# A change to a kernel

A Trainium2 kernel in raw Bass. Each change is traced through the code before it is run; then its result is given, and at the end why.

## The inputs

The reference program's inputs, by name, type and shape:

~~~text
x: float32 [3125, 256]
src: int32 [50000]
dst: int32 [50000]
L0_gnn_W1: float32 [256, 512]
L0_gnn_b1: float32 [512]
L0_gnn_W2: float32 [512, 512]
L0_gnn_b2: float32 [512]
L0_gnn_W3: float32 [512, 512]
L0_gnn_b3: float32 [512]
L0_gnn_Wfc: float32 [512, 256]
L0_gnn_bfc: float32 [256]
L0_ffn_gate_w: float32 [256, 8]
L0_ffn_gate_b: float32 [8]
L0_ffn_w1: float32 [8, 256, 1024]
L0_ffn_b1: float32 [8, 1024]
L0_ffn_w2: float32 [8, 1024, 256]
L0_ffn_b2: float32 [8, 256]
~~~

## The kernel

This version passes the check below. Parts that the changes do not touch are left out, as marked.

~~~python
from contextlib import ExitStack
import numpy as np
import concourse.bass as bass
from concourse import mybir
F32 = mybir.dt.float32
F32R = mybir.dt.float32r
F16 = mybir.dt.float16
I32 = mybir.dt.int32
U32 = mybir.dt.uint32
ALU = mybir.AluOpType
ACT = mybir.ActivationFunctionType
AX = mybir.AxisListType
RMAX = bass.bass_isa.ReduceOp.max
P = 128
N = 3125
D = 256
H = 512
NT = -(-N // P)
assert NT % 2 == 1
NP = NT * P
LAST = N - (NT - 1) * P
WD = 16
NW = NP // WD
WPT = P // WD
SQ = P // WD
SC = -(-N // SQ)
ETB = 4
ET = ETB * P
ET_USED = 392
assert ET_USED * P >= 50000
NOWHERE = 4095
GT = 3
THIRD, THIRD_BITS = 171, 9
assert all(n * THIRD >> THIRD_BITS == n // GT for n in range(ET))
RING = 4
WBUF = 4
STAGE = WPT
ROUND = float(3 << 22)
KF = (D // P, H // P, H // P)
CH = 7
CS = [c * N // CH for c in range(CH + 1)]
CUTS = (0, 2, 8, NT)
NPIECE = len(CUTS) - 1
LT = 2
SAVE_LAG = 6
NG = -(-NT // LT)
GN = LT * P
NE = 8
F = 1024
FM = F // P
C = -(-5 * N // (4 * NE))
CE = C + C % 2
SLOTS = NE * C
ROW = D + 2
ST = -(-C // P)
FMAX = float(np.finfo(np.float32).max)
def build(nc, io):
    E = io["src"].shape[0]
    EFULL = E // P
    EREST = E - EFULL * P
    with ExitStack() as ctx:
        def sb(name, shape, dt):
            return ctx.enter_context(nc.sbuf_tensor(name, shape, dt))
        def sem(name):
            return ctx.enter_context(nc.semaphore(name))
        t = {}
        at_at = -(-nc.sbuf_base // 32) * 32
        t["AT"] = sb("AT", [P, NT, NP], F16)
        work_at = -(-nc.sbuf_base // 32) * 32
        t["work"] = sb("work", [P, 13312], F32)
        def over_work(name, word, shape):
            return nc.alloc_sbuf_tensor_at(name, [P] + shape, F32R, offset=work_at + 4 * word)
        t["w_parts"] = [over_work(name, n * 4 * H, [4, H]) for n, name in enumerate(("w_hi", "w_lo"))]
        t["agg_parts"] = [[over_work(f"agg_{name}_{slot}", word + n * 4 * P, [4, P])
                           for n, name in enumerate(("hi", "lo"))] for slot, word in enumerate((12288, 4608, 8704))]
        t["ident"] = sb("ident", [P, P], F32)
        t["ident16"] = sb("ident16", [P, P], F16)
        for name, shape, dt in (
            ("stats", [P, NT, 6], F32), ("mean_var", [P, NT, 2], F32), ("rstd", [P, NT], F32),
            ("dinv", [P, NT], F32), ("logits", [P, NT, NE], F32), ("scale", [P, 3, 2], F32),
            ("stats2", [P, NT, 6], F32), ("mean_var2", [P, NT, 2], F32), ("var2", [P, NT], F32),
# ... lines 82 to 91 left out
        t["h_dram"] = nc.dram_tensor("h_dram", (H // P, P, NT, P), F32).ap()
        t["agg_dram"] = nc.dram_tensor("agg_dram", (H // P, P, N), F32).ap()
        t["rows_dram"] = nc.dram_tensor("rows_dram", (N, 2 * D), F32).ap()
        t["slots_out"] = nc.dram_tensor("slots_out", (SLOTS, D), F32).ap()
# ... lines 96 to 137 left out
def adjacency(nc, io, t, E, EFULL, EREST):
    with ExitStack() as ctx:
        def sb(name, shape, dt):
            return ctx.enter_context(nc.sbuf_tensor(name, shape, dt))
        def sem(name):
            return ctx.enter_context(nc.semaphore(name))
        AT, work, ident, ident16 = t["AT"], t["work"], t["ident"], t["ident16"]
        stats, mean_var, rstd, dinv = t["stats"], t["mean_var"], t["rstd"], t["dinv"]
        words = [0]
        def area(n):
            words[0] += n
            assert words[0] <= 13312
            return work[:, words[0] - n:words[0]]
# ... lines 151 to 153 left out
        low_of, key_of = area(ET), area(ET)
        stage = area(STAGE * 200).bitcast(F16).rearrange("p (r c) -> p r c", r=STAGE)
        x_tile = area(D)
# ... lines 157 to 171 left out
        reach = prep_f[:, o:o + 2 * NW * ETB].rearrange("p (w b) -> p w b", b=ETB)
        o += 2 * NW * ETB
        reach_1 = prep_f[:, o:o + 2 * NW]
        reach_all = prep_f[:, o + 2 * NW:o + 4 * NW]
        lo_f = prep_f[:, o + 4 * NW:o + 5 * NW]
        n_f = prep_f[:, o + 5 * NW:o + 6 * NW]
        ranges = sb("ranges", [P, NW + WPT, 2], I32)
        one16 = sb("one16", [P, 2], F16)
        zero16 = sb("zero16", [P, 32], F16)
        deg = sb("deg", [P, NT], F32)
# ... lines 182 to 185 left out
        win_ps = ctx.enter_context(nc.psum_tensor("win_ps", [P, WBUF, 512], F32))
        prep_ps = ctx.enter_context(nc.psum_tensor("prep_ps", [P, 2, 512], F32))
        deg_ps = ctx.enter_context(nc.psum_tensor("deg_ps", [P, 512], F32))
        edges_blank, edges_in = sem("edges_blank"), sem("edges_in")
        x_in, stats_set = sem("x_in"), sem("stats_set")
        pool_step, consts_set = sem("pool_step"), sem("consts_set")
        dve_step = sem("dve_step")
        keys_set, turned, reach_set, ranges_set = sem("keys_set"), sem("turned"), sem("reach_set"), sem("ranges_set")
        based, hots_ready, more_ready, more_free = sem("based"), sem("hots_ready"), sem("more_ready"), sem("more_free")
        win_ready, win_out = sem("win_ready"), sem("win_out")
        rows_landed = [sem(f"rows_landed_{q}") for q in range(STAGE)]
        diag_set, deg_added = sem("diag_set"), sem("deg_added")
        roots_set = sem("roots_set")
        block = ctx.enter_context(nc.Block())
        @block.sync
        def _(sp):
            sp.wait_ge(edges_blank, 2)
            for name, ints in (("dst", dst_i), ("src", src_i)):
                full = EFULL // P * P
                sp.dma_start(ints[:, 0:full].rearrange("p (b e) -> p b e", e=P),
                             io[name][0:full * P].rearrange("(b p e) -> p b e", p=P, e=P)).then_inc(edges_in, 16)
                sp.dma_start(ints[0:EFULL - full, full:full + P],
                             io[name][full * P:EFULL * P].rearrange("(p e) -> p e", e=P)).then_inc(edges_in, 16)
                sp.dma_start(ints[EFULL - full:EFULL - full + 1, full:full + EREST],
                             io[name][EFULL * P:E].rearrange("(p e) -> p e", p=1)).then_inc(edges_in, 16)
            sp.dma_start(x_tile, io["x"][0:P, :]).then_inc(x_in, 16)
            sp.wait_ge(consts_set, 10)
            for d in range(NT):
                if d + 1 < NT:
                    sp.wait_ge(stats_set, d + 1)
                    rows = min(P, N - (d + 1) * P)
                    sp.dma_start(x_tile[0:rows, :], io["x"][(d + 1) * P:(d + 1) * P + rows, :]).then_inc(x_in, 16)
                for q in range(WPT):
                    sp.wait_ge(win_out, d * WPT + q + 1)
                    sp.dma_start(AT[q * WD:(q + 1) * WD, d, 0:SQ * SC].rearrange("p (k s) -> p k s", k=SQ),
                                 stage[:, q, 0:SC]).then_inc(rows_landed[q], 16)
        @block.gpsimd
        def _(pool):
            pool.memset(dst_i[:, 3 * P:4 * P], NOWHERE).then_inc(edges_blank, 1)
            pool.memset(src_i[:, 3 * P:4 * P], NOWHERE).then_inc(edges_blank, 1)
            pool.memset(ident[:, :], 0.0).then_inc(pool_step, 1)
            pool.wait_ge(pool_step, 1)
            pool.affine_select(out=ident[:, :], in_=ident[:, :], compare_op=ALU.not_equal, fill=1.0, base=0,
                               pattern=[[-1, P]], channel_multiplier=1).then_inc(pool_step, 1)
            pool.wait_ge(pool_step, 2)
            pool.tensor_copy(ident16[:, :], ident[:, :]).then_inc(consts_set, 1)
            pool.iota(win_lo, [[P, NW]], base=0, channel_multiplier=0,
                      allow_small_or_imprecise_dtypes=True).then_inc(consts_set, 1)
            pool.iota(win_hi, [[P, NW]], base=P - 1, channel_multiplier=0,
                      allow_small_or_imprecise_dtypes=True).then_inc(consts_set, 1)
            pool.iota(tile_no[:, 0:4], [[P, ETB]], base=1, channel_multiplier=1,
                      allow_small_or_imprecise_dtypes=True).then_inc(consts_set, 1)
            pool.iota(tile_no[:, 4:8], [[-P, ETB]], base=ET, channel_multiplier=-1,
                      allow_small_or_imprecise_dtypes=True).then_inc(consts_set, 1)
            pool.iota(iota_row, [[1, 400]], base=0, channel_multiplier=0,
                      allow_small_or_imprecise_dtypes=True).then_inc(consts_set, 1)
            pool.memset(ranges[:, NW:NW + WPT, :], 1).then_inc(consts_set, 1)
            pool.memset(one16[:, :], 1.0).then_inc(consts_set, 1)
            pool.memset(zero16[:, :], 0.0).then_inc(consts_set, 1)
            pool.wait_ge(reach_set, 1)
            pool.partition_all_reduce(reach_all, reach_1, P, RMAX).then_inc(reach_set, 1)
            pool.wait_ge(ranges_set, 4)
            pool.memset(AT[:, :, SQ * SC:NP], 0.0).then_inc(consts_set, 1)
            pool.wait_ge(consts_set, 10)
            for d in range(NT):
                for q in range(WPT):
                    pool.wait_ge(rows_landed[q], 16 * (d + 1))
                pool.tensor_tensor(AT[:, d, d * P:(d + 1) * P], AT[:, d, d * P:(d + 1) * P], ident16[:, :],
                                   ALU.add).then_inc(diag_set, 1)
        @block.vector
        def _(dve):
            done = [0]
            def then(ins):
                done[0] += 1
                ins.then_inc(dve_step, 1)
                dve.wait_ge(dve_step, done[0])
            dve.wait_ge(edges_in, 96)
            then(dve.tensor_scalar(q_f, src_i, 1.0 / SC, 0.5 / SC - 0.5, ALU.mult, ALU.add))
            then(dve.tensor_scalar(q_f, q_f, ROUND, None, ALU.add))
            then(dve.tensor_scalar(q_f, q_f, -ROUND, None, ALU.add))
            dve.scalar_tensor_tensor(out=low_f, in0=q_f, scalar=-float(SC), in1=src_i, op0=ALU.mult,
                                     op1=ALU.add).then_inc(keys_set, 1)
            dve.scalar_tensor_tensor(out=key_f, in0=dst_i, scalar=float(SQ), in1=q_f, op0=ALU.mult,
                                     op1=ALU.add).then_inc(keys_set, 1)
            dve.wait_ge(keys_set, 2)
            keys = key_f.rearrange("p (b e) -> p b e", b=ETB)
            then(dve.tensor_reduce(kmin, keys, AX.X, ALU.min))
            then(dve.tensor_reduce(kmax, keys, AX.X, ALU.max))
            dve.wait_ge(consts_set, 9)
            for b in range(ETB):
                dve.tensor_scalar(to_hi[:, :, b], win_hi, kmin[:, b:b + 1], tile_no[:, b:b + 1], ALU.is_ge, ALU.mult)
                then(dve.tensor_scalar(from_lo[:, :, b], win_hi, kmin[:, b:b + 1], tile_no[:, 4 + b:5 + b],
                                       ALU.is_ge, ALU.mult))
                dve.scalar_tensor_tensor(out=reach[:, 0:NW, b], in0=win_lo, scalar=kmax[:, b:b + 1],
                                         in1=to_hi[:, :, b], op0=ALU.is_le, op1=ALU.mult)
                then(dve.scalar_tensor_tensor(out=reach[:, NW:2 * NW, b], in0=win_lo, scalar=kmax[:, b:b + 1],
                                              in1=from_lo[:, :, b], op0=ALU.is_le, op1=ALU.mult))
            dve.tensor_reduce(reach_1, reach, AX.X, ALU.max).then_inc(reach_set, 1)
            dve.wait_ge(turned, 1)
            dve.tensor_copy(low_of, prep_ps[:, 0, :]).then_inc(ranges_set, 1)
            dve.wait_ge(turned, 2)
            dve.tensor_scalar(key_of, prep_ps[:, 1, :], float(WPT * P), None, ALU.add).then_inc(ranges_set, 1)
            dve.wait_ge(reach_set, 2)
            then(dve.tensor_scalar(lo_f, reach_all[:, NW:2 * NW], -1.0, float(ET), ALU.mult, ALU.add))
            then(dve.tensor_tensor(n_f, reach_all[:, 0:NW], lo_f, ALU.subtract))
            then(dve.tensor_scalar(n_f, n_f, 1.0, float(GT - 1), ALU.max, ALU.add))
            then(dve.tensor_scalar(n_i, n_f, float(THIRD), None, ALU.mult))
            dve.tensor_scalar(ranges[:, 0:NW, 0], n_i, THIRD_BITS, None,
                              ALU.logical_shift_right).then_inc(ranges_set, 1)
            dve.tensor_scalar(ranges[:, 0:NW, 1], lo_f, float(ET - GT), None, ALU.min).then_inc(ranges_set, 1)
            dve.wait_ge(ranges_set, 4)
            more = dve.alloc_register("dve_more")
            tile = dve.alloc_register("dve_edge_tile")
            range_regs = [dve.alloc_register(f"dve_range_{n}") for n in range(2 * WPT)]
            dve.reg_mov(more, 0)
            last_n, last_lo = dve.alloc_register("dve_last_n"), dve.alloc_register("dve_last_lo")
            def hots(ring, q, first):
                for g in range(GT):
                    dve.tensor_scalar(src_hots[:, ring, g, 0:SC], iota_row[:, 0:SC], low_of[:, bass.ds(first + g, 1)],
                                      None, ALU.is_equal)
                    last = dve.tensor_scalar(dst_hots[:, ring, g, :], iota_row[:, 0:P],
                                             key_of[:, bass.ds(first + g, 1)], float(-q * P), ALU.subtract,
                                             ALU.is_equal)
                return last
            def load_ranges(d):
                dve.load(range_regs, ranges[0:1, bass.ds(d * WPT, WPT), :].rearrange("p w r -> p (w r)"))
            def block(d, q, n, lo):
                n = dve.snap(n, min_val=1, max_val=ET // GT + 1)
                first = dve.snap(lo, min_val=0, max_val=ET - GT)
                dve.wait_ge(win_ready, d * WPT + (q + 1))
                hots(q % RING, q, first).then_inc(hots_ready, 1)
                with dve.If(n > 1):
                    dve.reg_mov(tile, lo)
                    with dve.Fori(1, n):
                        dve.reg_add(tile, tile, GT)
                        c = dve.snap(more, min_val=0, max_val=NW * (ET // GT + 1))
                        dve.wait_ge(more_free, c + 1)
                        hots(RING, q, dve.snap(tile, min_val=GT, max_val=ET - GT)).then_inc(more_ready, 1)
                        dve.reg_add(more, more, 1)
            dve.sem_inc(more_ready, 1)
            dve.sem_inc(hots_ready, 1)
            dve.load(range_regs, ranges[0:1, 0:WPT, :].rearrange("p w r -> p (w r)"))
            with dve.Fori(0, NT) as d:
                dve.wait_ge(x_in, d * 16 + 16)
                dve.bn_stats(stats[:, bass.ds(d, 1), :].rearrange("p a s -> p (a s)"), x_tile).then_inc(stats_set, 1)
                dve.wait_ge(hots_ready, d * WPT + 1)
                dve.wait_ge(more_ready, dve.snap(more, min_val=0, max_val=NW * (ET // GT + 1)) + 1)
                dve.tensor_scalar(key_of[:, 0:ET_USED], key_of[:, 0:ET_USED], -float(WPT * P), None,
                                  ALU.add).then_inc(based, 1)
                dve.wait_ge(based, d + 1)
                for q in range(WPT - 1):
                    block(d, q, range_regs[2 * q], range_regs[2 * q + 1])
                dve.reg_mov(last_n, range_regs[2 * WPT - 2])
                dve.reg_mov(last_lo, range_regs[2 * WPT - 1])
                load_ranges(d + 1)
                block(d, WPT - 1, last_n, last_lo)
            dve.wait_ge(stats_set, NT)
            for tile in range(NT):
                last = dve.bn_aggr(mean_var[:, tile, :], stats[:, tile, :])
            then(last)
            dve.tensor_scalar(var[:, :], mean_var[:, :, 1], 1e-5, None, ALU.add).then_inc(roots_set, 1)
            dve.wait_ge(deg_added, 1)
            dve.tensor_copy(deg[:, :], deg_ps[:, 0:NT]).then_inc(roots_set, 1)
            dve.wait_ge(roots_set, 4)
            for value, r in ((var, rstd), (deg, dinv)):
                then(dve.reciprocal(r[:, :], (vroot if r is rstd else root)[:, :]))
                then(dve.tensor_tensor(newton[:, :], r[:, :], r[:, :], ALU.mult))
                then(dve.scalar_tensor_tensor(out=newton[:, :], in0=newton[:, :], scalar=-0.5, in1=value[:, :],
                                              op0=ALU.mult, op1=ALU.mult))
                then(dve.scalar_tensor_tensor(out=r[:, :], in0=newton[:, :], scalar=1.5, in1=r[:, :],
                                              op0=ALU.add, op1=ALU.mult))
        @block.scalar
        def _(act):
            for w in range(NW):
                act.wait_ge(win_ready, RING + w + 1)
                if w >= STAGE:
                    act.wait_ge(rows_landed[w % STAGE], 16 * (w // STAGE))
                act.activation(stage[:, w % STAGE, 0:SC], win_ps[:, w % WBUF, 0:SC], ACT.Copy).then_inc(win_out, 1)
            act.wait_ge(roots_set, 1)
            act.activation(vroot[:, :], var[:, :], ACT.Sqrt).then_inc(roots_set, 1)
            act.wait_ge(roots_set, 3)
            act.activation(root[:, :], deg[:, :], ACT.Sqrt).then_inc(roots_set, 1)
        @block.tensor
        def _(pe):
            pe.wait_ge(consts_set, 9)
            for n, field in enumerate((low_f, key_f)):
                pe.wait_ge(keys_set, n + 1)
                for b in range(ETB):
                    mm = pe.transpose(prep_ps[:, n, b * P:(b + 1) * P], field[:, b * P:(b + 1) * P], ident[:, :])
                mm.then_inc(turned, 1)
            pe.matmul(deg_ps[:, 0:NT], ident16[:, :], zero16[:, 0:NT], start=True, stop=False, skip_group_check=True)
            pe.wait_ge(ranges_set, 4)
            pe.sem_inc(win_ready, RING)
            pe.sem_inc(more_free, 1)
            more = pe.alloc_register("pe_more")
            range_regs = [pe.alloc_register(f"pe_range_{n}") for n in range(2 * WPT)]
            pe.reg_mov(more, 0)
            def add(q, ring, g, first, last):
                return pe.matmul(win_ps[:, q % WBUF, 0:SC], dst_hots[:, ring, g, :], src_hots[:, ring, g, 0:SC],
                                 start=first, stop=last, skip_group_check=True)
            def window(d, q, n):
                if not (isinstance(d, int) and d * WPT + q < WBUF):
                    pe.wait_ge(win_out, d * WPT + (q - WBUF + 1))
                pe.wait_ge(hots_ready, d * WPT + (q + 2))
                for g in range(GT - 1):
                    add(q, q % RING, g, g == 0, False)
                with pe.If(n > 1):
                    with pe.Fori(1, n):
                        c = pe.snap(more, min_val=0, max_val=NW * (ET // GT + 1))
                        pe.wait_ge(more_ready, c + 2)
                        for g in range(GT):
                            mm = add(q, RING, g, False, False)
                        mm.then_inc(more_free, 1)
                        pe.reg_add(more, more, 1)
                add(q, q % RING, GT - 1, False, True).then_inc(win_ready, 1)
            def degrees(d):
                pe.wait_ge(diag_set, d + 1)
                row = AT[:, d, :] if isinstance(d, int) else AT[:, bass.ds(d, 1), :].rearrange("p a n -> p (a n)")
                for s in range(NT):
                    mm = pe.matmul(deg_ps[:, s:s + 1], row[:, s * P:(s + 1) * P], one16[:, 0:1], start=False,
                                   stop=False, skip_group_check=True)
                return mm
            def destinations(d):
                pe.load(range_regs, ranges[0:1, bass.ds(d * WPT, WPT), :].rearrange("p w r -> p (w r)"))
                n_of = [pe.snap(range_regs[2 * q], min_val=1, max_val=ET // GT + 1) for q in range(WPT)]
                for q in range(WPT):
                    window(d, q, n_of[q])
            destinations(0)
            destinations(1)
            with pe.Fori(0, NT - 2) as d:
                destinations(d + 2)
                degrees(d)
            degrees(NT - 2)
            degrees(NT - 1).then_inc(deg_added, 1)
def convolutions(nc, io, t):
    with ExitStack() as ctx:
        def sem(name):
            return ctx.enter_context(nc.semaphore(name))
        AT, work, ident, ident16 = t["AT"], t["work"], t["ident"], t["ident16"]
        mean_var, rstd, dinv, logits = t["mean_var"], t["rstd"], t["dinv"], t["logits"]
        scale, stats2, mean_var2, var2, root2, rstd2, newton2 = (
            t[name] for name in ("scale", "stats2", "mean_var2", "var2", "root2", "rstd2", "newton2"))
        h_dram, agg_dram = t["h_dram"], t["agg_dram"]
        h_in = work[:, 0:3200].rearrange("p (t f) -> p t f", t=NT)
        parts = [work[:, a:a + 3200].bitcast(F16).rearrange("p (c t f) -> p c t f", c=2, t=NT)
                 for a in (3200, 6400)]
        agg_st = work[:, 9600:9600 + N]
        w_hi, w_lo = t["w_parts"]
        agg_parts = t["agg_parts"]
# ... lines 435 to 445 left out
        banks = ctx.enter_context(nc.psum_tensor("banks", [P, 8, 512], F32))
# ... lines 447 to 468 left out
        first = [sum(KF[:layer]) for layer in range(4)]
        weights = [(io[f"L0_gnn_W{n}"], io[f"L0_gnn_b{n}"]) for n in (1, 2, 3)]
        nact, ndve = (CH + 1) // 2, CH // 2
        def rows(tile):
            return P if tile < NT - 1 else LAST
        def landed(n, i):
            return 16 * (n + 1 + (min(n + 1, KF[0]) if i == NPIECE - 1 else 0))
        block = ctx.enter_context(nc.Block())
        @block.sync
        def _(sp):
            stored = 0
            for layer, k in enumerate(KF):
# ... lines 481 to 503 left out
                def load_aggregates(g):
                    nonlocal chunks_in
                    a, b = g * GN, min(N, (g + 1) * GN)
                    while chunks_in < CH and CS[chunks_in] < b:
                        sp.wait_ge(agg_stored[chunks_in], 16 * first[layer + 1])
                        chunks_in += 1
                    sp.dma_start(agg_in[g % 3][:, 0:k, 0:b - a],
                                 agg_dram[0:k, :, a:b].rearrange("k p n -> p k n")).then_inc(group_landed[g % 3], 16)
# ... lines 512 to 532 left out
                def save_rows(g):
                    a, b = g * LT, min(NT, (g + 1) * LT)
                    sp.wait_ge(xn_set, b)
                    full = min(b, NT - 1)
                    for dram, lo, tiles, done in ((t["rows_dram"], 0, x2, t["rows_saved"]),
                                                  (t["rows_dram"], D, xn2, t["rows_saved"]),
                                                  (io["out"], 0, x2, t["x_shown"])):
                        if full > a:
                            sp.dma_start(dram[a * P:full * P, lo:lo + D].rearrange("(t p) d -> p t d", p=P),
                                         tiles[:, a:full, 0:D]).then_inc(done, 16)
                        if b == NT:
                            sp.dma_start(dram[full * P:N, lo:lo + D], tiles[0:LAST, full, 0:D]).then_inc(done, 16)
# ... lines 545 to 621 left out
        def _(dve):
            done = [0]
            def then(ins):
                done[0] += 1
                ins.then_inc(conv_step, 1)
                dve.wait_ge(conv_step, done[0])
            def aggregate_out(n, layer):
                for c in range(1, CH, 2):
                    dve.wait_ge(agg_ready, CH * n + c + 1)
                    if n:
                        dve.wait_ge(agg_stored[c], 16 * n)
                    dve.tensor_scalar(agg_st[:, CS[c]:CS[c + 1]], banks[:, c, 0:CS[c + 1] - CS[c]],
                                      scale[:, layer, 1:2], None, ALU.mult).then_inc(agg_out_dve, 1)
            def residual(tile):
                m = rows(tile)
                dve.wait_ge(xb_set, tile + 1)
                dve.wait_ge(o_ready, tile + 1)
                dve.tensor_tensor(x2[0:m, tile, :], banks[0:m, 4 + tile % 2, 0:D], x2[0:m, tile, :],
                                  ALU.add).then_inc(x2_set, 1)
                dve.wait_ge(x2_set, tile + 1)
                then(dve.bn_stats(stats2[0:m, tile, :], x2[0:m, tile, :]))
                then(dve.bn_aggr(mean_var2[0:m, tile, :], stats2[0:m, tile, :]))
                dve.tensor_scalar(var2[0:m, tile:tile + 1], mean_var2[0:m, tile, 1:2], 1e-5, None,
                                  ALU.add).then_inc(var_set, 1)
            def normed(tile):
                m = rows(tile)
                v, root, r, a = (arr[0:m, tile:tile + 1] for arr in (var2, root2, rstd2, newton2))
                dve.wait_ge(root_set, tile + 1)
                then(dve.reciprocal(r, root))
                then(dve.tensor_tensor(a, r, r, ALU.mult))
                then(dve.scalar_tensor_tensor(out=a, in0=a, scalar=-0.5, in1=v, op0=ALU.mult, op1=ALU.mult))
                then(dve.scalar_tensor_tensor(out=r, in0=a, scalar=1.5, in1=r, op0=ALU.add, op1=ALU.mult))
                dve.tensor_scalar(xn2[0:m, tile, 0:D], x2[0:m, tile, :], mean_var2[0:m, tile, 0:1], r,
                                  ALU.subtract, ALU.mult).then_inc(xn_set, 1)
            then(dve.tensor_tensor(rstd[:, :], rstd[:, :], dinv[:, :], ALU.mult))
            dve.wait_ge(pads_set, 5)
            for layer, k in enumerate(KF):
# ... lines 659 to 680 left out
                for tile in range(NT + 4):
                    if tile < NT:
# ... lines 683 to 687 left out
                        if tile < 2:
                            for c in range(CH):
                                dve.wait_ge(agg_stored[c], 16 * first[layer + 1])
                        dve.scalar_tensor_tensor(out=y_ring[0:m, at % 2, :], in0=banks[0:m, tile % 2, :],
                                                 scalar=dinv[0:m, tile:tile + 1], in1=bias[0:m, :],
# ... lines 693 to 733 left out
        def _(act):
            def aggregate_out(n, layer):
                for c in range(0, CH, 2):
                    act.wait_ge(agg_ready, CH * n + c + 1)
                    if n:
                        act.wait_ge(agg_stored[c], 16 * n)
                    else:
                        act.wait_ge(pads_out, 16)
                    act.activation(agg_st[:, CS[c]:CS[c + 1]], banks[:, c, 0:CS[c + 1] - CS[c]], ACT.Copy,
                                   scale=scale[:, layer, 1:2]).then_inc(agg_out_act, 1)
            def agg_high(layer, tile):
# ... lines 745 to 748 left out
                if tile < 3 and agg_parts[at % 3] is agg_parts[0]:
                    for c in range(CH):
                        act.wait_ge(agg_stored[c], 16 * first[layer + 1])
                act.wait_ge(group_landed[g % 3], 16 * (layer * len(range(g % 3, NG, 3)) + (g // 3 + 1) * (1 + layer // 2)))
                if at >= 3:
# ... lines 754 to 756 left out
            def turned_out(tile):
                m = rows(tile)
                act.wait_ge(h3_turned, tile + 1)
                if tile >= 2:
                    act.wait_ge(o_ready, tile - 1)
                act.activation(h3t_parts[tile % 2][0][:, :, 0:m],
                               banks[:, 2 + tile % 2, :].rearrange("p (k m) -> p k m", k=4)[:, :, 0:m],
                               ACT.Copy).then_inc(h3t_hi_set, 1)
            def root(tile):
                m = rows(tile)
                act.wait_ge(var_set, tile + 1)
                act.activation(root2[0:m, tile:tile + 1], var2[0:m, tile:tile + 1], ACT.Sqrt).then_inc(root_set, 1)
            def xn_out(tile):
                m = rows(tile)
                act.wait_ge(xn_turned, tile + 1)
                if tile >= 2:
                    act.wait_ge(logit_ready, tile - 1)
                act.activation(xnt[:, tile % 2, :, 0:m],
                               banks[:, 6, :].rearrange("p (r k m) -> p r k m", r=2, k=2)[:, tile % 2, :, 0:m],
                               ACT.Copy).then_inc(xnt_set, 1)
            act.wait_ge(pads_set, 5)
            for layer, k in enumerate(KF):
                if layer:
                    act.wait_ge(scale_set, layer)
                for j in range(k):
# ... lines 782 to 790 left out
                    if j:
                        aggregate_out(n - 1, layer)
                act.wait_ge(parts_set, NPIECE * first[layer + 1])
                for half in range(k // 2):
                    act.wait_ge(w_landed, 16 * (first[layer] // 2 + half + 1))
                    act.activation(w_hi[:, 2 * half:2 * half + 2, :], w_in, ACT.Copy).then_inc(w_hi_set, 1)
                aggregate_out(first[layer + 1] - 1, layer)
# ... lines 798 to 833 left out
        def _(pe):
            def turn_h3(tile):
                m = rows(tile)
                pe.wait_ge(relu_out, 2 * NT + tile + 1)
                if tile >= 2:
                    pe.wait_ge(h3t_lo_set, tile - 1)
                for kk in range(4):
                    mm = pe.transpose(banks[:, 2 + tile % 2, kk * P:kk * P + m],
                                      h_ring[0:m, (2 * NT + tile) % 3, kk * P:(kk + 1) * P], ident[0:m, 0:m])
                mm.then_inc(h3_turned, 1)
            def head(tile):
                m = rows(tile)
                if tile == 0:
                    pe.wait_ge(wfc_lo_set, 1)
# ... lines 848 to 851 left out
                for kk in range(4):
                    for a, b in ((hi, wfc_hi), (hi, wfc_lo), (lo, wfc_hi)):
                        mm = pe.matmul(banks[0:m, 4 + tile % 2, 0:D], a[:, kk, 0:m], b[:, kk, :],
                                       start=(kk == 0 and a is hi and b is wfc_hi), stop=(kk == 3 and a is lo))
                mm.then_inc(o_ready, 1)
            def turn_xn(tile):
                m = rows(tile)
                pe.wait_ge(xn_set, tile + 1)
                if tile:
                    pe.wait_ge(xnt_set, tile)
                for kk in range(2):
                    mm = pe.transpose(banks[:, 6, (tile % 2) * 2 * P + kk * P:(tile % 2) * 2 * P + kk * P + m],
                                      xn2[0:m, tile, kk * P:(kk + 1) * P], ident[0:m, 0:m])
                mm.then_inc(xn_turned, 1)
            def gate(tile):
                m = rows(tile)
                pe.wait_ge(xnt_set, tile + 1)
                for kk in range(2):
                    mm = pe.matmul(banks[0:m, 7, tile * NE:(tile + 1) * NE], xnt[:, tile % 2, kk, 0:m],
                                   gate_w[:, kk, :], start=(kk == 0), stop=(kk == 1))
                mm.then_inc(logit_ready, 1)
            for layer, k in enumerate(KF):
                for j in range(k):
                    n = first[layer] + j
                    pe.wait_ge(parts_set, NPIECE * n + 1)
                    for c in range(CH):
                        if n:
                            pe.wait_ge(agg_out_dve if c % 2 else agg_out_act,
                                       (n - 1) * (ndve if c % 2 else nact) + c // 2 + 1)
                        for part in range(2):
                            pe.matmul(banks[:, c, 0:CS[c + 1] - CS[c]], parts[n % 2][:, part, 0, :],
                                      AT[:, 0, CS[c]:CS[c + 1]], start=(part == 0), stop=False)
                    for i in range(NPIECE):
                        if i:
                            pe.wait_ge(parts_set, NPIECE * n + i + 1)
                        with pe.Fori(max(1, CUTS[i]), min(NT - 1, CUTS[i + 1])) as d:
                            for part in range(2):
                                for c in range(CH):
                                    pe.matmul(banks[:, c, 0:CS[c + 1] - CS[c]],
                                              parts[n % 2][:, part, bass.ds(d, 1), :].rearrange("p a f -> p (a f)"),
                                              AT[:, bass.ds(d, 1), CS[c]:CS[c + 1]].rearrange("p a n -> p (a n)"),
                                              start=False, stop=False)
                    for c in range(CH):
                        for part in range(2):
                            mm = pe.matmul(banks[:, c, 0:CS[c + 1] - CS[c]], parts[n % 2][:, part, NT - 1, :],
                                           AT[:, NT - 1, CS[c]:CS[c + 1]], start=False, stop=(part == 1))
                        mm.then_inc(agg_ready, 1)
                pe.wait_ge(agg_out_act, first[layer + 1] * nact)
                pe.wait_ge(agg_out_dve, first[layer + 1] * ndve)
                pe.wait_ge(w_lo_set, first[layer + 1] // 2)
                for tile in range(NT if layer < 2 else NT + 5):
                    if tile < NT:
                        m = rows(tile)
                        at = layer * NT + tile
                        pe.wait_ge(agg_lo_set, at + 1)
                        if tile >= 2:
                            pe.wait_ge(z_out, at - 1)
                        hi, lo = agg_parts[at % 3]
                        for kk in range(k):
                            for a, b in ((hi, w_hi), (hi, w_lo), (lo, w_hi)):
                                mm = pe.matmul(banks[0:m, tile % 2, :], a[:, kk, 0:m], b[:, kk, :],
                                               start=(kk == 0 and b is w_hi and a is hi),
                                               stop=(kk == k - 1 and a is lo))
                        mm.then_inc(z_ready, 1)
                    if layer == 2:
                        for stage, lag in ((turn_h3, 1), (head, 2), (turn_xn, 4), (gate, 5)):
                            if 0 <= tile - lag < NT:
                                stage(tile - lag)
def experts(nc, io, t):
    with ExitStack() as ctx:
        def sem(name):
            return ctx.enter_context(nc.semaphore(name))
        work, ident, logits, z = t["work"], t["ident"], t["logits"], t["free"]
        slots_out, rows_dram = t["slots_out"], t["rows_dram"]
        x2, xn2, w1_in, w2_in, b2, b1_rows, b1t = (z[n] for n in ("x2", "xn2", "w1_in", "w2_in", "b2", "b1_rows", "b1t"))
# ... lines 927 to 940 left out
        def small(*shape, dt=F32):
            n = int(np.prod(shape))
            lo = gate_words[0]
            gate_words[0] += n
            v = work[:, lo:lo + n]
            v = v if dt is F32 else v.bitcast(dt)
            return v if len(shape) == 1 else v.rearrange("p (t e) -> p t e", e=shape[1])
# ... lines 948 to 958 left out
        banks = ctx.enter_context(nc.psum_tensor("expert_banks", [P, 8, 512], F32))
        consts_set, pool_step, gate_step = sem("ffn_consts_set"), sem("ffn_pool_step"), sem("gate_step")
        less_set, ex_set, hot_set, counted = sem("less_set"), sem("ex_set"), sem("hot_set"), sem("counted")
        values_set, lanes_set, slots_found, slots_set = sem("values_set"), sem("lanes_set"), sem("slots_found"), sem("slots_set")
# ... lines 963 to 973 left out
        sum_set, out_stored, guard_step = sem("sum_set"), sem("out_stored"), sem("guard_step")
        def rows(tile):
            return P if tile < NT - 1 else LAST
        def slot_rows(s):
            return min(P, C - s * P)
        def whole(dram, e, tiles):
            if tiles == "full":
                return dram[e * C:e * C + (ST - 1) * P, :].rearrange("(s p) d -> p s d", p=P)
            return dram[e * C + (ST - 1) * P:(e + 1) * C, :]
# ... lines 983 to 1009 left out
        def _(pool):
# ... lines 1011 to 1013 left out
            pool.iota(e_less, [[0, NT], [1, NE]], base=-NE, channel_multiplier=0,
                      allow_small_or_imprecise_dtypes=True).then_inc(consts_set, 1)
            pool.iota(token, [[P, NT]], base=1, channel_multiplier=1,
                      allow_small_or_imprecise_dtypes=True).then_inc(consts_set, 1)
            pool.memset(finite[:, :], 0.0).then_inc(consts_set, 1)
            pool.iota(columns, [[1, NE * ST]], base=-NE * ST, channel_multiplier=0,
                      allow_small_or_imprecise_dtypes=True).then_inc(consts_set, 1)
            pool.iota(lanes, [[1, P]], base=1, channel_multiplier=0,
                      allow_small_or_imprecise_dtypes=True).then_inc(consts_set, 1)
            pool.iota(e_valid, [[0, NT], [1, NE]], base=-NE, channel_multiplier=0,
                      allow_small_or_imprecise_dtypes=True).then_inc(pool_step, 1)
            pool.memset(tri, 1.0).then_inc(pool_step, 1)
            pool.memset(ones, 1.0).then_inc(consts_set, 1)
# ... lines 1027 to 1029 left out
            pool.affine_select(out=tri, in_=tri, compare_op=ALU.is_ge, fill=0.0, base=0, pattern=[[1, P]],
                               channel_multiplier=-1).then_inc(consts_set, 1)
            pool.wait_ge(t["rows_saved"], 16 * 2 * (NG + (LT > 1 and NT % LT == 0)))
            pool.memset(slot_rows_in, 0.0).then_inc(rows_blank, 1)
            def fetch(e):
                if e >= 2:
                    pool.wait_ge(out_rows_set, ST * (e - 1))
                for s in range(ST):
                    m = slot_rows(s)
                    pool.indirect_dma_start(
                        out=slot_rows_in[0:m, e % 2, s, :], out_offset=None, in_=rows_dram[:, :],
                        in_offset=bass.IndirectOffsetOnAxis(ap=slot_token[0:m, e * ST + s:e * ST + s + 1], axis=0),
                        bounds_check=N - 1, oob_is_err=False,
                    ).then_inc(rows_in[e % 2], 16)
            pool.wait_ge(rows_blank, 1)
            pool.wait_ge(slots_set, 1)
            fetch(0)
            pool.wait_ge(t["x_shown"], 16 * (NG + (LT > 1 and NT % LT == 0)))
            for e in range(NE):
                if e + 1 < NE:
# ... lines 1050 to 1074 left out
            def then(ins):
                done[0] += 1
                ins.then_inc(gate_step, 1)
                dve.wait_ge(gate_step, done[0])
            def by_expert(v):
                return v.rearrange("p (t o) -> p t o", o=1).to_broadcast([P, NT, NE])
# ... lines 1081 to 1125 left out
            def xst_low(e):
                for k in range(2):
                    dve.wait_ge(xst_hi_set, 2 * e + k + 1)
                    dve.tensor_tensor(xst_lo[:, k, 0:C], banks[:, k, 0:C], xst_hi[:, k, 0:C].bitcast(F32),
                                      ALU.subtract).then_inc(xst_lo_set, 1)
            def w1_low(e, k):
                dve.wait_ge(w1_hi_set, e + 1)
                dve.tensor_tensor(w1_parts[e % 2][1][:, k, :], w1_in[:, e % 2, k, :],
                                  w1_parts[e % 2][0][:, k, :].bitcast(F32), ALU.subtract).then_inc(w1_lo_set, 1)
# ... lines 1135 to 1192 left out
                def after(ins):
                    steps[0] += 1
                    ins.then_inc(guard_step, 1)
                    dve.wait_ge(guard_step, steps[0])
# ... lines 1197 to 1214 left out
            def xst_high(e):
                for k in range(2):
                    act.wait_ge(xs_turned, 2 * e + k + 1)
                    act.activation(xst_hi[:, k, 0:C], banks[:, k, 0:C], ACT.Copy).then_inc(xst_hi_set, 1)
            def w1_high(e):
                act.wait_ge(t["w1_landed"][e % 2], 16 * (e // 2 + 1))
                act.activation(w1_parts[e % 2][0][:, :, :], w1_in[:, e % 2, :, :], ACT.Copy).then_inc(w1_hi_set, 1)
            def hid_high(g):
                act.wait_ge(hid_full_set, g + 1)
                act.activation(hid_hi[:, g % FM, 0:C], hid_full[:, g % 3, 0:C], ACT.Copy).then_inc(hid_hi_set, 1)
# ... lines 1225 to 1242 left out
        def _(pe):
            pe.wait_ge(t["b_landed"], 32)
            pe.transpose(banks[:, 5, 0:NE * FM], b1_rows, ident[0:NE * FM, 0:NE * FM]).then_inc(b1_turned, 1)
            pe.wait_ge(consts_set, 8)
            pe.wait_ge(hot_set, 1)
            pe.matmul(banks[:, 7, 0:NT * NE], tri, hot16, start=True, stop=False, skip_group_check=True)
            for back_by in range(1, NT):
                mm = pe.matmul(banks[:, 7, back_by * NE:NT * NE], ones, hot16[:, 0:(NT - back_by) * NE],
                               start=False, stop=(back_by == NT - 1), skip_group_check=True)
            mm.then_inc(counted, 1)
            pe.wait_ge(values_set, 2)
            for tile in range(NT):
                pe.wait_ge(lanes_set, tile + 1)
                mm = pe.matmul(banks[:, 6, 0:2 * NE * ST], lane_hots[:, tile, :],
                               column_values[:, tile, :, :].rearrange("p v c -> p (v c)"), start=(tile == 0),
                               stop=(tile == NT - 1))
            mm.then_inc(slots_found, 1)
            def turn_slots(e):
                pe.wait_ge(rows_in[e % 2], 16 * ST * (e // 2 + 1))
                for k in range(2):
                    if e:
                        pe.wait_ge(xst_lo_set, 2 * (e - 1) + k + 1)
                    for s in range(ST):
                        m = slot_rows(s)
                        mm = pe.transpose(banks[:, k, s * P:s * P + m], slot_rows_in[0:m, e % 2, s, D + k * P:D + (k + 1) * P],
                                          ident[0:m, 0:m])
                    mm.then_inc(xs_turned, 1)
            turn_slots(0)
            for e in range(NE):
                pe.wait_ge(w1_lo_set, 2 * (e + 1))
                pe.wait_ge(xst_lo_set, 2 * e + 2)
                if e == 0 and CE > C:
                    pe.wait_ge(xst_pad, 2)
                w1_hi, w1_lo = w1_parts[e % 2]
                for m in range(FM):
                    g = e * FM + m
                    if g >= 3:
                        pe.wait_ge(hid_full_set, g - 2)
                    for k in range(2):
                        for a, b in ((w1_hi, xst_hi), (w1_hi, xst_lo), (w1_lo, xst_hi)):
                            mm = pe.matmul(banks[:, 2 + g % 3, 0:CE], a[:, k, m * P:(m + 1) * P], b[:, k, :],
                                           start=(k == 0 and a is w1_hi and b is xst_hi),
                                           stop=(k == 1 and a is w1_lo))
                    mm.then_inc(hid_ready, 1)
                if e + 1 < NE:
                    turn_slots(e + 1)
# ... lines 1289 to 1291 left out
                for s in range(ST):
# ... lines 1293 to 1296 left out
                    for k in range(FM):
                        if s == 0:
                            pe.wait_ge(hid_lo_set, e * FM + k + 1)
                        for a, b in ((hid_hi, w2_hi), (hid_hi, w2_lo), (hid_lo, w2_hi)):
                            mm = pe.matmul(banks[0:m, 5 + s % 2, 0:D], a[:, k, s * P:s * P + m], b[:, k, :],
                                           start=(k == 0 and a is hid_hi and b is w2_hi),
                                           stop=(k == FM - 1 and a is hid_lo))
                    mm.then_inc(y_ready, 1)
_INS = ["x", "src", "dst", "L0_gnn_W1", "L0_gnn_b1", "L0_gnn_W2", "L0_gnn_b2", "L0_gnn_W3", "L0_gnn_b3",
        "L0_gnn_Wfc", "L0_gnn_bfc", "L0_ffn_gate_w", "L0_ffn_gate_b", "L0_ffn_w1", "L0_ffn_b1", "L0_ffn_w2",
        "L0_ffn_b2"]
def kernel(**inputs):
    import concourse.bacc as bacc
    from concourse.bass_utils import run_bass_kernel_spmd
    nc = bacc.Bacc("TRN2", target_bir_lowering=False, num_devices=1, dynamic_dma_scratch_size=4096)
    arrays, io = {}, {}
    for name in _INS:
        a = np.ascontiguousarray(inputs[name])
        arrays[f"in_{name}"] = a
        io[name] = nc.dram_tensor(f"in_{name}", a.shape, mybir.dt.from_np(a.dtype), kind="ExternalInput").ap()
    io["out"] = nc.dram_tensor("out", (N, D), F32, kind="ExternalOutput").ap()
# ... lines 1318 to 1321 left out
~~~

## The check

Each version is built for the chip and then run in the instruction-level simulator with its race detector on. The run must end, and the outputs must be finite and agree with the reference within bounds. A version can fail by a data race, a semaphore race, a deadlock, NaN or inf, wrong values, a read of memory that it has not written, or a refusal by the build. The simulator fills memory that was never written with NaN and refuses most reads of bytes that still belong to an earlier tile.

## Change 1, to the kernel above

~~~diff
--- before.py
+++ after.py
@@ -54,6 +54,9 @@
 ROW = D + 2
 ST = -(-C // P)
 FMAX = float(np.finfo(np.float32).max)
+BUSY_BEFORE_AGG = (12, 44, 44)
+BUSY_BEFORE_GEMM = (31, 31, 46)
+BUSY_BEFORE_EXPERTS = 24
 def build(nc, io):
     E = io["src"].shape[0]
     EFULL = E // P
@@ -211,10 +214,10 @@
             sp.dma_start(x_tile, io["x"][0:P, :]).then_inc(x_in, 16)
             sp.wait_ge(consts_set, 10)
             for d in range(NT):
-                if d + 1 < NT:
-                    sp.wait_ge(stats_set, d + 1)
-                    rows = min(P, N - (d + 1) * P)
-                    sp.dma_start(x_tile[0:rows, :], io["x"][(d + 1) * P:(d + 1) * P + rows, :]).then_inc(x_in, 16)
+                if d:
+                    sp.wait_ge(stats_set, d)
+                    rows = min(P, N - d * P)
+                    sp.dma_start(x_tile[0:rows, :], io["x"][d * P:d * P + rows, :]).then_inc(x_in, 16)
                 for q in range(WPT):
                     sp.wait_ge(win_out, d * WPT + q + 1)
                     sp.dma_start(AT[q * WD:(q + 1) * WD, d, 0:SQ * SC].rearrange("p (k s) -> p k s", k=SQ),
@@ -299,21 +302,31 @@
             range_regs = [dve.alloc_register(f"dve_range_{n}") for n in range(2 * WPT)]
             dve.reg_mov(more, 0)
             last_n, last_lo = dve.alloc_register("dve_last_n"), dve.alloc_register("dve_last_lo")
-            def hots(ring, q, first):
+            def hots(ring, q, first, key_wait=None):
                 for g in range(GT):
                     dve.tensor_scalar(src_hots[:, ring, g, 0:SC], iota_row[:, 0:SC], low_of[:, bass.ds(first + g, 1)],
                                       None, ALU.is_equal)
+                    if g == 0 and key_wait is not None:
+                        dve.wait_ge(based, key_wait)
                     last = dve.tensor_scalar(dst_hots[:, ring, g, :], iota_row[:, 0:P],
                                              key_of[:, bass.ds(first + g, 1)], float(-q * P), ALU.subtract,
                                              ALU.is_equal)
                 return last
             def load_ranges(d):
                 dve.load(range_regs, ranges[0:1, bass.ds(d * WPT, WPT), :].rearrange("p w r -> p (w r)"))
+            def statistics(d):
+                dve.wait_ge(x_in, d * 16 + 16)
+                dve.bn_stats(stats[:, bass.ds(d, 1), :].rearrange("p a s -> p (a s)"), x_tile).then_inc(stats_set, 1)
+            def lower_keys(d):
+                dve.wait_ge(hots_ready, d * WPT + 1)
+                dve.wait_ge(more_ready, dve.snap(more, min_val=0, max_val=NW * (ET // GT + 1)) + 1)
+                dve.tensor_scalar(key_of[:, 0:ET_USED], key_of[:, 0:ET_USED], -float(WPT * P), None,
+                                  ALU.add).then_inc(based, 1)
             def block(d, q, n, lo):
                 n = dve.snap(n, min_val=1, max_val=ET // GT + 1)
                 first = dve.snap(lo, min_val=0, max_val=ET - GT)
                 dve.wait_ge(win_ready, d * WPT + (q + 1))
-                hots(q % RING, q, first).then_inc(hots_ready, 1)
+                hots(q % RING, q, first, None if q else d + 1).then_inc(hots_ready, 1)
                 with dve.If(n > 1):
                     dve.reg_mov(tile, lo)
                     with dve.Fori(1, n):
@@ -326,17 +339,12 @@
             dve.sem_inc(hots_ready, 1)
             dve.load(range_regs, ranges[0:1, 0:WPT, :].rearrange("p w r -> p (w r)"))
             with dve.Fori(0, NT) as d:
-                dve.wait_ge(x_in, d * 16 + 16)
-                dve.bn_stats(stats[:, bass.ds(d, 1), :].rearrange("p a s -> p (a s)"), x_tile).then_inc(stats_set, 1)
-                dve.wait_ge(hots_ready, d * WPT + 1)
-                dve.wait_ge(more_ready, dve.snap(more, min_val=0, max_val=NW * (ET // GT + 1)) + 1)
-                dve.tensor_scalar(key_of[:, 0:ET_USED], key_of[:, 0:ET_USED], -float(WPT * P), None,
-                                  ALU.add).then_inc(based, 1)
-                dve.wait_ge(based, d + 1)
+                lower_keys(d)
                 for q in range(WPT - 1):
                     block(d, q, range_regs[2 * q], range_regs[2 * q + 1])
                 dve.reg_mov(last_n, range_regs[2 * WPT - 2])
                 dve.reg_mov(last_lo, range_regs[2 * WPT - 1])
+                statistics(d)
                 load_ranges(d + 1)
                 block(d, WPT - 1, last_n, last_lo)
             dve.wait_ge(stats_set, NT)
@@ -383,6 +391,12 @@
             def add(q, ring, g, first, last):
                 return pe.matmul(win_ps[:, q % WBUF, 0:SC], dst_hots[:, ring, g, :], src_hots[:, ring, g, 0:SC],
                                  start=first, stop=last, skip_group_check=True)
+            def degrees(d, q):
+                row = AT[:, d, :] if isinstance(d, int) else AT[:, bass.ds(d, 1), :].rearrange("p a n -> p (a n)")
+                for s in range(q * NT // WPT, (q + 1) * NT // WPT):
+                    mm = pe.matmul(deg_ps[:, s:s + 1], row[:, s * P:(s + 1) * P], one16[:, 0:1], start=False,
+                                   stop=False, skip_group_check=True)
+                return mm
             def window(d, q, n):
                 if not (isinstance(d, int) and d * WPT + q < WBUF):
                     pe.wait_ge(win_out, d * WPT + (q - WBUF + 1))
@@ -398,25 +412,24 @@
                         mm.then_inc(more_free, 1)
                         pe.reg_add(more, more, 1)
                 add(q, q % RING, GT - 1, False, True).then_inc(win_ready, 1)
-            def degrees(d):
-                pe.wait_ge(diag_set, d + 1)
-                row = AT[:, d, :] if isinstance(d, int) else AT[:, bass.ds(d, 1), :].rearrange("p a n -> p (a n)")
-                for s in range(NT):
-                    mm = pe.matmul(deg_ps[:, s:s + 1], row[:, s * P:(s + 1) * P], one16[:, 0:1], start=False,
-                                   stop=False, skip_group_check=True)
-                return mm
-            def destinations(d):
+            def destinations(d, before):
                 pe.load(range_regs, ranges[0:1, bass.ds(d * WPT, WPT), :].rearrange("p w r -> p (w r)"))
                 n_of = [pe.snap(range_regs[2 * q], min_val=1, max_val=ET // GT + 1) for q in range(WPT)]
                 for q in range(WPT):
                     window(d, q, n_of[q])
-            destinations(0)
-            destinations(1)
+                    if before is not None:
+                        if q == 0:
+                            pe.wait_ge(diag_set, before + 1)
+                        degrees(before, q)
+            destinations(0, None)
+            destinations(1, None)
             with pe.Fori(0, NT - 2) as d:
-                destinations(d + 2)
-                degrees(d)
-            degrees(NT - 2)
-            degrees(NT - 1).then_inc(deg_added, 1)
+                destinations(d + 2, d)
+            for d in (NT - 2, NT - 1):
+                pe.wait_ge(diag_set, d + 1)
+                for q in range(WPT):
+                    mm = degrees(d, q)
+            mm.then_inc(deg_added, 1)
 def convolutions(nc, io, t):
     with ExitStack() as ctx:
         def sem(name):
@@ -870,7 +883,11 @@
                     mm = pe.matmul(banks[0:m, 7, tile * NE:(tile + 1) * NE], xnt[:, tile % 2, kk, 0:m],
                                    gate_w[:, kk, :], start=(kk == 0), stop=(kk == 1))
                 mm.then_inc(logit_ready, 1)
+            def keep_busy(count):
+                for _ in range(count):
+                    pe.matmul(banks[:, 7, 0:P], ident[:, :], ident[:, :], start=True, stop=True)
             for layer, k in enumerate(KF):
+                keep_busy(BUSY_BEFORE_AGG[layer])
                 for j in range(k):
                     n = first[layer] + j
                     pe.wait_ge(parts_set, NPIECE * n + 1)
@@ -896,6 +913,7 @@
                             mm = pe.matmul(banks[:, c, 0:CS[c + 1] - CS[c]], parts[n % 2][:, part, NT - 1, :],
                                            AT[:, NT - 1, CS[c]:CS[c + 1]], start=False, stop=(part == 1))
                         mm.then_inc(agg_ready, 1)
+                keep_busy(BUSY_BEFORE_GEMM[layer])
                 pe.wait_ge(agg_out_act, first[layer + 1] * nact)
                 pe.wait_ge(agg_out_dve, first[layer + 1] * ndve)
                 pe.wait_ge(w_lo_set, first[layer + 1] // 2)
@@ -1267,6 +1285,8 @@
                         mm = pe.transpose(banks[:, k, s * P:s * P + m], slot_rows_in[0:m, e % 2, s, D + k * P:D + (k + 1) * P],
                                           ident[0:m, 0:m])
                     mm.then_inc(xs_turned, 1)
+            for _ in range(BUSY_BEFORE_EXPERTS):
+                pe.matmul(banks[:, 6, 0:P], ident[:, :], ident[:, :], start=True, stop=True)
             turn_slots(0)
             for e in range(NE):
                 pe.wait_ge(w1_lo_set, 2 * (e + 1))
~~~

### Trace

1. Diff in order.
 - Constants: BUSY_BEFORE_AGG (12, 44, 44), BUSY_BEFORE_GEMM (31, 31, 46), BUSY_BEFORE_EXPERTS 24.
 - SP: the load of x tile d moves into iteration d (x_tile, x_in, stats_set).
 - hots: optional wait on `based` between the first src_hots write and the first dst_hots write.
 - DVE loop: lower_keys(d) first; statistics(d) now before block(d, 7); the direct `based` wait goes.
 - PE: degrees split into eight pieces, interleaved with the windows (AT, deg_ps, diag_set).
 - convolutions: keep_busy writes `banks[:, 7, 0:P]` before the aggregation and before the GEMM.
 - experts: 24 matmuls into `banks[:, 6, 0:P]` before turn_slots(0).

2. x loads. Is any tile loaded twice, or over a pending read? Tile 0 is loaded before the loop. At d=1 SP waits stats_set 1, then loads rows 128:256; at d=12 it waits 12; at d=24 it waits 24 and loads LAST = 3125-3072 = 53 rows. That makes 25 loads, with x_in ending at 400. The DVE waits `d * 16 + 16` and increments stats_set on bn_stats itself, so only one load is in flight at a time and x_tile is free when overwritten. `dve.wait_ge(stats_set, NT)` still gets 25.

3. Can the late load deadlock? SP reaches iteration d only after win_out 8d. Window (d-1,7) needs hots from block(d-1,7), which precedes statistics(d) by a whole iteration. ACT needs rows_landed of the window eight back, which SP already issued. At d=1: statistics(1) needs x load 1, which needs stats_set 1 and win_out 8; window 7 needs hots_ready 9 = 1 + 8, given by block(0,7). The PE in destinations(1) carries no diag wait. No cycle.

4. Keys. Does any key_of read overtake the lowering? lower_keys(d) waits hots_ready 8d+1, the preset one plus all earlier blocks, and more_ready for the extra groups, so earlier readers are finished. In block(d,0), the g=0 src_hots write reads low_of only; then `dve.wait_ge(based, key_wait)` with d+1 precedes the first key_of read. Blocks 1 to 7 come later on the same queue, and the extra groups of q=0 also follow the wait. The src_hots slot itself is guarded by `dve.wait_ge(win_ready, d * WPT + (q + 1))`, which with the preset 4 means window w-4 is finished. Closed by that pair of waits.

5. load_ranges(d+1) at d=24 reads 200:208 of a buffer of NW + WPT = 208 entries, and last_n and last_lo are moved out beforehand. statistics between them touches no such register.

6. Degrees pieces. `range(q * NT // WPT, (q + 1) * NT // WPT)` gives 0:3, 3:6, 6:9, 9:12, 12:15, 15:18, 18:21, 21:25, so all 25 columns appear once. The wait `diag_set, before + 1` stands after window q=0, ahead of piece 0. For Fori d=0: destinations(2, 0) waits diag 1, which needs the eight rows of d=0; these need windows 0 to 7, already issued by the PE, and SP iteration 0. For d=22: window (24,0), then diag 23, with windows of 22 long issued. SP iteration d needs stats_set d, given before block(d-1,7). No cycle. The tail handles 23 and 24, and the last matmul carries deg_added. deg_ps is a different bank from win_ps, and start=False everywhere after the zeroing matmul keeps its accumulation intact. Interleaved groups in other banks do not clear its bits: the Trainium skill's PSUM page limits the clear to the output's own bank.

7. keep_busy in convolutions. Who else uses bank 7? Aggregation takes banks 0 to 6 (CH = 7). GEMM outputs use 0 and 1, h3 transposes 2 and 3, the head 4 and 5, xn transposes 6. Gate logits use bank 7, columns 0:200, only within layer 2's tile loop. The last keep_busy, 46 matmuls, precedes that loop on the same in-order matmul stream, and each gate group begins with start=True. Readers of logits depend on logit_ready, which follows. ident is a [128,128] fp32 SBUF tile made in the first phase and already used by PE transposes; output is 128 fp32 columns, inside one bank. Legal, and no reader is disturbed.

8. Experts, the 24 matmuls. What does bank 6 hold at that point? The PE lines just before are
 `mm = pe.matmul(banks[:, 6, 0:2 * NE * ST], lane_hots..., column_values..., start=(tile == 0), stop=(tile == NT - 1))`
 and `mm.then_inc(slots_found, 1)`. C = ceil(15625/32) = 489 and ST = 4, so the slot table fills columns 0:64 of bank 6. It is the expert routing result, to be taken out by another engine once slots_found reaches 1.

9. Does any PE wait separate that from the new loop? After the increment come only the def of turn_slots, which issues nothing, and then `for _ in range(BUSY_BEFORE_EXPERTS)`. The first wait afterwards is inside turn_slots(0): `pe.wait_ge(rows_in[e % 2], 16 * ST * (e // 2 + 1))`. rows_in follows `pool.wait_ge(slots_set, 1)`, so this wait covers at most the table reads up to that first increment of slots_set, but it stands after the 24 matmuls. In the passing code the next writes of the PE were all behind it.

10. Does the write meet the read? The new output 0:128 covers all of 0:64 on all 128 partitions. The first new matmul can start immediately after tile 24's matmul, while the reader is only released by slots_found. The consuming lines are partly left out, but the table exists in bank 6 alone, GpSimd cannot read PSUM, and `slots_set` must derive from it; a DVE or ACT read of bank 6 after slots_found is therefore forced. Nothing orders it against the new writes. Even disjoint columns would break the bank rule: the Trainium skill's PSUM page says a TensorE write and another engine's access to one bank and quadrant at once is a collision.

11. Consequence for values: each new matmul has start=True and writes identity, so a late read finds 0 or 1 in place of token numbers. That would spoil the routing, but the unordered pair is what the race detector meets as the two accesses occur, before outputs are compared.

12. Weighing. The x move, the key wait, the split degrees and the bank 7 work all close. The bank 6 loop does not: the write follows slots_found with no wait for the table's reader, on every schedule. The forecast is a data race on PSUM bank 6, with wrong values as the lesser alternative if it were not reported.

Verdict before the run: it fails with a data race (chance of passing: 3 in 100).

### Result

The version failed with a data race.

~~~text
PsumBankConflict: PSUM bank conflict (core 0): DVE READ(expert_banks) and the earlier PE WRITE(expert_banks) both use PSUM bank 6, partitions 0-31, and nothing orders them: the earlier instruction is PE instruction #6399 and engine DVE is only synchronized with PE instructions through #6390.
Prior Instruction I-12216 :  PE Matmult out=[dt.float32@expert_banks_set+3072:[[4096, 128], [1, 128]]] in=[dt.float32@ident_set:[[128, 128], [1, 128]], dt.float32@ident_set:[[128, 128], [1, 128]]] start_tensor_calc=True stop_tensor_calc=True tile_size=(128, 128) tile_position=(0, 0) 
Current Instruction I-10698 : DVE TensorScalarPtr wait:S[slots_found]>=1 out=[dt.float32@slot_empty_set:[[32, 128], [1, 32]]] in=[dt.float32@expert_banks_set+3072:[[4096, 128], [1, 32]], 0, 3126] op0=AluOpType.is_equal reverse0=False op1=AluOpType.mult reverse1=False apply_transpose=False is_tensor_scalar_addr=False is_scalar_tensor_tensor=False is_tensor_tensor_scan=False negate_second_output=False  update:S[gate_step]++1
~~~

## Trying a fix

Steps 8 to 10 found it: I-10698 is the DVE read of `banks[:, 6, 0:32]` after `slots_found`, ordered only through PE #6390, while busy matmul #6399 writes bank 6. The filler needs a bank with no pending reader; bank 2 is next written by the first hidden matmul.

~~~diff
--- before.py
+++ after.py
@@ -1287,5 +1287,5 @@
                     mm.then_inc(xs_turned, 1)
             for _ in range(BUSY_BEFORE_EXPERTS):
-                pe.matmul(banks[:, 6, 0:P], ident[:, :], ident[:, :], start=True, stop=True)
+                pe.matmul(banks[:, 2, 0:P], ident[:, :], ident[:, :], start=True, stop=True)
             turn_slots(0)
             for e in range(NE):
~~~

Bank 6 keeps the slot table until its readers finish. On bank 2 the hidden group follows in PE order, opens with `start=True`, and releases its reader through `hid_ready`, so no filler value survives. The filler in bank 7 of the convolutions ends before the gate and was passed in this run. The risks are a left-out use of bank 2 and a later fault that the stop hid; both look small. Chance of passing: 91 in 100.

The patched version passed the check.

The run confirms that the filler in bank 2 passes this check; the patched version was not run on a chip. The patch cures the fault: no filler matmul now writes bank 6, where the DVE reads the slot table. It gives up nothing of the change: the count of 24 and the loop's place stay. That `hid_ready` releases bank 2's reader rests on left-out lines. Bank 0, next written by `turn_slots(0)`, is another candidate, not run.

## Why change 1 failed

The Trainium skill's PSUM page gives the rule: accesses by two engines to one bank and quadrant must be ordered, whatever columns they touch. A semaphore that releases the reader does not hold back the writer.

Before the change, the PE's next step was the wait on `rows_in` in `turn_slots(0)`, and Pool issues those fetches only after `slots_set`. That `slots_set` comes after the reported read of the table rests on left-out lines.

A run on a chip could go wrong too (not run): the PSUM page gives `PSUM_COLLISION` and wrong read data for overlapping accesses, and a read after the overwrite would get identity values instead of the table.

The trace in hindsight. Steps 8 to 10 decided it, and they hold. Step 10 inferred the reader from left-out lines; the message names it as DVE. The patched version keeps the x move, key wait, split degrees and bank 7 matmuls, so the simulator accepts those, which settles nothing about the chip. Step 11's spoiled routing remains not run.

To carry over. When matmuls are added, as filler or otherwise, check which accesses another engine makes to the target PSUM bank in the quadrants written, and whether something orders the new writes against each of them.
